# A change to a kernel

A Trainium2 kernel in raw Bass. Each change is traced through the code before it is run; then its result is given, and at the end why.

## The reference

~~~python
import numpy as np
import jax
import jax.numpy as jnp
def _softmax(x, axis=-1):
    return jax.nn.softmax(x, axis=axis)
def _gelu(x):
    return jax.nn.gelu(x, approximate=True)
def _silu(x):
    return jax.nn.silu(x)
def _sigmoid(x):
    return jax.nn.sigmoid(x)
def _layernorm(x, axis=-1, eps=1e-05):
    m = jnp.mean(x, axis=axis, keepdims=True)
    v = jnp.var(x, axis=axis, keepdims=True)
    return (x - m) / jnp.sqrt(v + eps)
def _scatter_add(tgt, idx, src, axis=0):
    return tgt.at[idx].add(src)
def _segment_sum(src, seg, n):
    return jax.ops.segment_sum(src, seg, n)
kernel_name = 'mk_prb_d1_jaxref_r2_24aaca'
def setup_inputs(seed: int=0):
    np.random.seed(seed)
    _w = jnp.asarray
    def _L0_attn_setup():
        import jax, jax.numpy as jnp
        import numpy as np
        EMB = 512
        HEADS = 16
        HEAD_DIM = EMB // HEADS
        key = jax.random.key(seed)
        ks = jax.random.split(key, 5)
        B, N = (2, 1024)
        x = jax.random.normal(ks[0], (B, N, EMB), dtype=jnp.float32)
        lim_qkv = 1.0 / np.sqrt(EMB)
        qkv_w = jax.random.uniform(ks[1], (3 * EMB, EMB), minval=-lim_qkv, maxval=lim_qkv, dtype=jnp.float32)
        qkv_b = jax.random.uniform(ks[2], (3 * EMB,), minval=-lim_qkv, maxval=lim_qkv, dtype=jnp.float32)
        proj_w = jax.random.uniform(ks[3], (EMB, EMB), minval=-lim_qkv, maxval=lim_qkv, dtype=jnp.float32)
        proj_b = jax.random.uniform(ks[4], (EMB,), minval=-lim_qkv, maxval=lim_qkv, dtype=jnp.float32)
        return {'x': x, 'qkv_w': qkv_w, 'qkv_b': qkv_b, 'proj_w': proj_w, 'proj_b': proj_b}
    _L0_attn_in = _L0_attn_setup()
    def _L0_ffn_setup():
        import jax, jax.numpy as jnp
        import numpy as np
        TOP_K = 2
        key = jax.random.key(seed)
        ks = jax.random.split(key, 6)
        B, S, D, E = (8, 2048, 512, 8)
        s = 1.0 / np.sqrt(D)
        return {'x': jax.random.normal(ks[0], (B, S, D), dtype=jnp.float32), 'Wr': jax.random.normal(ks[1], (D, E), dtype=jnp.float32) * s, 'br': jnp.zeros((E,), dtype=jnp.float32), 'W1': jax.random.normal(ks[2], (E, D, D), dtype=jnp.float32) * s, 'b1': jnp.zeros((E, D), dtype=jnp.float32), 'W2': jax.random.normal(ks[3], (E, D, D), dtype=jnp.float32) * s, 'b2': jnp.zeros((E, D), dtype=jnp.float32)}
    _L0_ffn_in = _L0_ffn_setup()
    _d = {'L0_attn_x': _L0_attn_in['x'], 'L0_attn_qkv_w': _L0_attn_in['qkv_w'], 'L0_attn_qkv_b': _L0_attn_in['qkv_b'], 'L0_attn_proj_w': _L0_attn_in['proj_w'], 'L0_attn_proj_b': _L0_attn_in['proj_b'], 'L0_ffn_Wr': _L0_ffn_in['Wr'], 'L0_ffn_br': _L0_ffn_in['br'], 'L0_ffn_W1': _L0_ffn_in['W1'], 'L0_ffn_b1': _L0_ffn_in['b1'], 'L0_ffn_W2': _L0_ffn_in['W2'], 'L0_ffn_b2': _L0_ffn_in['b2']}
    _x0 = _d['L0_attn_x']
    _d['L0_attn_x'] = jax.random.normal(jax.random.fold_in(jax.random.key(seed), 1), (4, 2048, 512), dtype=_x0.dtype)
    del _x0
    return _d
def reference(L0_attn_x, L0_attn_qkv_w, L0_attn_qkv_b, L0_attn_proj_w, L0_attn_proj_b, L0_ffn_Wr, L0_ffn_br, L0_ffn_W1, L0_ffn_b1, L0_ffn_W2, L0_ffn_b2):
    def _L0_attn_ref(x, qkv_w, qkv_b, proj_w, proj_b):
        import jax, jax.numpy as jnp
        import numpy as np
        EMB = 512
        HEADS = 16
        HEAD_DIM = EMB // HEADS
        B, N, C = x.shape
        scale = HEAD_DIM ** (-0.5)
        qkv = jnp.einsum('bnc,dc->bnd', x, qkv_w) + qkv_b
        qkv = qkv.reshape(B, N, 3, HEADS, HEAD_DIM).transpose(2, 0, 3, 1, 4)
        q, k, v = (qkv[0], qkv[1], qkv[2])
        attn = jnp.einsum('bhqd,bhkd->bhqk', q, k) * scale
        attn = jax.nn.softmax(attn, axis=-1)
        out = jnp.einsum('bhqk,bhkd->bhqd', attn, v)
        out = out.transpose(0, 2, 1, 3).reshape(B, N, C)
        return jnp.einsum('bnc,dc->bnd', out, proj_w) + proj_b
    def _L0_ffn_ref(x, Wr, br, W1, b1, W2, b2):
        import jax, jax.numpy as jnp
        import numpy as np
        TOP_K = 2
        k = TOP_K
        scores0 = x[:, 0, :] @ Wr + br
        _, idx = jax.lax.top_k(scores0, k)
        W1g, b1g = (W1[idx], b1[idx])
        W2g, b2g = (W2[idx], b2[idx])
        h = jnp.einsum('bsd,bkde->bkse', x, W1g) + b1g[:, :, None, :]
        h = jax.nn.gelu(h, approximate=False)
        o = jnp.einsum('bkse,bkef->bksf', h, W2g) + b2g[:, :, None, :]
        return jnp.sum(o, axis=1) / k
    x = L0_attn_x
    xn = _layernorm(x, axis=-1)
    x = x + _L0_attn_ref(xn, L0_attn_qkv_w, L0_attn_qkv_b, L0_attn_proj_w, L0_attn_proj_b) + _L0_ffn_ref(xn, L0_ffn_Wr, L0_ffn_br, L0_ffn_W1, L0_ffn_b1, L0_ffn_W2, L0_ffn_b2)
    return x
_drawn_inputs = setup_inputs
def setup_inputs(seed=0):
    import zlib
    import numpy as np
    out = dict(_drawn_inputs(seed))
    spreads = {'L0_ffn_br': (0.0, 0.1), 'L0_ffn_b1': (0.0, 0.1), 'L0_ffn_b2': (0.0, 0.1)}
    factors = {'L0_attn_qkv_w': 3.531, 'L0_attn_qkv_b': 4.175, 'L0_attn_proj_b': 3.037}
    for name, (base, spread) in spreads.items():
        noise = np.random.default_rng([zlib.crc32(name.encode()), seed]).standard_normal(out[name].shape)
        drawn = base * np.exp(spread * noise) if base else spread * noise
        out[name] = jnp.asarray(drawn.astype(out[name].dtype))
    for name, factor in factors.items():
        out[name] = (out[name] * factor).astype(out[name].dtype)
    return out
~~~

## The kernel

This version passes the check below. Parts that the changes do not touch are left out, as marked.

~~~python
import concourse.bass as bass
from concourse import mybir
from contextlib import ExitStack
F32 = mybir.dt.float32
F32R = mybir.dt.float32r
U32 = mybir.dt.uint32
ALU = mybir.AluOpType
ACT = mybir.ActivationFunctionType
AX = mybir.AxisListType
P = 128
B, N, C = 4, 2048, 512
H, D = 16, 32
E = 8
EPS = 1e-5
SCALE = float(D) ** -0.5
CC = C // P
TOK = 512
NCH = N // TOK
TT = TOK // P
HQ = H // 4
NQ = B * HQ
KT = N // P
def since(base, count):
    return base + max(count, 0)
def dense_stage(nc, x, x0, wqkvT, qk_bT, v_b, wr, br, w1, b1T, w2, b2, proj_b, qh_d, ql_d, kh_d, kl_d, v_d, y_d):
    NW = 3 * C
    WP = 2 * C
    ORDER = ["qk"] * 8 + ["v"] * 4 + ["h", "h", "t"] * 4
    PER = {k: ORDER.count(k) for k in ("qk", "v", "h", "t")}
    ctx = ExitStack()
    with ctx:
        def sb(name, shape, dt):
            return ctx.enter_context(nc.sbuf_tensor(name, shape, dt))
        def sem(name):
            return ctx.enter_context(nc.semaphore(name))
# ... lines 36 to 72 left out
        rot = [ctx.enter_context(nc.psum_tensor(f"rot{i}", [P, 512], F32)) for i in range(4)]
        acc = [ctx.enter_context(nc.psum_tensor(f"acc{i}", [P, 512], F32)) for i in range(TT)]
# ... lines 75 to 93 left out
        NPRE = CC * NW // WP
        NEXP = 2 * 2 * CC * C // WP
# ... lines 96 to 114 left out
        with nc.Block() as block:
# ... lines 116 to 194 left out
            def _(pool):
                pool.memset(ident[:, :], 0.0).then_inc(zeroed, 1)
                pool.wait_ge(zeroed, 1)
                pool.affine_select(out=ident[:, :], in_=ident[:, :], compare_op=ALU.not_equal, fill=1.0, base=0,
                                   pattern=[[-1, P]], channel_multiplier=1).then_inc(ident_ok, 1)
                def inverse_deviation(rows, cols, count):
                    pool.wait_ge(var_ready, count)
                    pool.tensor_tensor(rstd[0:rows, 0:cols], var_eps[0:rows, 0:cols], minus_half[0:rows, 0:cols],
                                       ALU.pow).then_inc(rstd_done, 1)
                pool.memset(minus_half[:, :], -0.5).then_inc(zeroed, 1)
                pool.wait_ge(zeroed, 2)
                inverse_deviation(B, 1, 1)
                inverse_deviation(P, TT, 2)
                def turn(b, last):
                    for i in range(NCH):
                        if not (last and i == NCH - 1):
                            inverse_deviation(P, TT, b * NCH + i + 3)
                        for j in range(8):
                            n = i * 8 + j
                            pool.wait_ge(h_hi_done, b * NCH * 8 + n + 1)
                            pool.wait_ge(*used_hidden(b, i, j))
                            pool.tensor_tensor(h_lo[:, n % 2, :], h_f[:, n % 2, :], h_hi[:, n % 2, :].bitcast(F32),
                                               ALU.subtract).then_inc(h_lo_done, 1)
                        for t in range(TT):
                            n = i * TT + t
                            if n == 0:
                                pool.wait_ge(bias_done, b + 1)
                            pool.wait_ge(y_added, b * NCH * TT + n + 1)
                            pool.tensor_tensor(y_out[:, t % 2, :], y_out[:, t % 2, :], y_bias[:, :], ALU.add).then_inc(y_done, 1)
                turn(0, False)
                with pool.Fori(1, B - 1) as b:
                    turn(b, False)
                turn(B - 1, True)
            @block.scalar
            def _(act):
                loaded = [0, 0]
                for k in range(NPRE):
                    loaded[k % 2] += 16 * (2 if (k * WP) % NW + WP > NW else 1)
                    act.wait_ge(stage_ld[k % 2], loaded[k % 2])
                    act.activation(wq_flat[0][:, k * WP:(k + 1) * WP], stage[:, k % 2, :], ACT.Copy).then_inc(w_hi_done, 1)
                def transposed_hi(b, n, s, t):
                    act.wait_ge(ready["t"], b * NCH * TT + n + 1)
                    act.activation(xnT_hi[:, s, :, t * P:(t + 1) * P],
                                   rot[bank_of_t(n)][:, :].rearrange("p (c n) -> p c n", n=P), ACT.Copy).then_inc(t_hi, 1)
                for t in range(TT):
                    transposed_hi(0, t, 0, t)
                def turn(b, last):
                    for i in range(NCH):
                        for m in range(8):
                            n = i * 8 + m
                            act.wait_ge(ready["qk"], b * NCH * 8 + n + 1)
                            if n == 0:
                                act.wait_ge(const_ld, 80)
                            act.wait_ge(qk_st[m % 2], since(b * NCH * 4 * 32, (n // 2) * 32))
                            act.activation(qk_hi[:, m % 2, :], rot[m % 4][:, :], ACT.Identity,
                                           bias=qk_bias[:, m:m + 1]).then_inc(qk_hi_done, 1)
                            if i == 0:
                                act.wait_ge(stage_ld[m % 2], loaded[m % 2] + 16 * (NEXP // 2 * b + m // 2 + 1))
                                act.wait_ge(o_ready, b * NCH * TT)
                                act.activation(we_flat[0][:, m * WP:(m + 1) * WP], stage[:, m % 2, :], ACT.Copy,
                                               scale=0.5 if m // 2 % 2 else 1.0).then_inc(w_hi_done, 1)
                        for j in range(8):
                            n = i * 8 + j
                            if n == 0:
                                act.wait_ge(b1_ld, b * 32 + 32)
                            act.wait_ge(ready["h"], b * NCH * 8 + n + 1)
                            act.wait_ge(h_lo_done, since(b * NCH * 8, n - 1))
                            act.activation(h_f[:, j % 2, :], rot[bank_of_h(j)][:, :], ACT.Gelu,
                                           bias=b1_sb[:, j // 4, j % 4:j % 4 + 1]).then_inc(gelu_done, 1)
                            if j % 2 and not (last and i == NCH - 1):
                                transposed_hi(b, i * TT + TT + j // 2, (i + 1) % 2, j // 2)
                turn(0, False)
                with act.Fori(1, B - 1) as b:
                    turn(b, False)
                turn(B - 1, True)
# ... lines 270 to 369 left out
            def _(pe):
# ... lines 371 to 394 left out
                def turn(b, last):
                    for i in range(NCH):
                        s = i % 2
                        pe.wait_ge(t_hi, b * NCH * TT + (i + 1) * TT)
                        pe.wait_ge(t_lo, b * NCH * TT + (i + 1) * TT)
                        if i == 0:
                            pe.wait_ge(w_lo_done, b * NEXP + NPRE)
                        u = 0
                        for m in range(8):
                            if m > 0:
                                pe.wait_ge(*used_bank(b, i, u, last))
                            cols = slice(m * P, (m + 1) * P)
                            split_product(rot[u % 4][:, :], [((wq_hi[:, c, cols], wq_lo[:, c, cols]), (xnT_hi[:, s, c, :], xnT_lo[:, s, c, :]))
                                                             for c in range(CC)], True, True).then_inc(ready["qk"], 1)
                            u += 1
                        for t in range(TT):
                            pe.wait_ge(*used_bank(b, i, u, last))
                            rows = slice(t * P, (t + 1) * P)
                            split_product(rot[u % 4][:, :], [((xnT_hi[:, s, c, rows], xnT_lo[:, s, c, rows]), (wq_hi[:, c, 2 * C:], wq_lo[:, c, 2 * C:]))
                                                             for c in range(CC)], True, True).then_inc(ready["v"], 1)
                            u += 1
                        for j in range(9):
                            if j < 8:
                                if i == 0:
                                    pe.wait_ge(w_lo_done, b * NEXP + NPRE + (j // 4 + 1) * 4)
                                pe.wait_ge(*used_bank(b, i, u, last))
                                e, cols = j // 4, slice(j % 4 * P, (j % 4 + 1) * P)
                                split_product(rot[u % 4][:, :], [((we_hi[:, e, 0, c, cols], we_lo[:, e, 0, c, cols]), (xnT_hi[:, s, c, :], xnT_lo[:, s, c, :]))
                                                                 for c in range(CC)], True, True).then_inc(ready["h"], 1)
                                u += 1
                            if j % 2 and j < 8:
                                if not (last and i == NCH - 1):
                                    pe.wait_ge(*used_bank(b, i, u, last))
                                    transpose_tile(b, i * TT + TT + j // 2, j // 2)
                                u += 1
                            if j > 0:
                                k = j - 1
                                pe.wait_ge(h_hi_done, b * NCH * 8 + i * 8 + k + 1)
                                pe.wait_ge(h_lo_done, b * NCH * 8 + i * 8 + k + 1)
                                for t in range(TT):
                                    if k == 0:
                                        pe.wait_ge(y_added, since(b * NCH * TT, i * TT + t + 1 - TT))
                                    rows = slice(t * P, (t + 1) * P)
                                    op = split_product(acc[t][:, :], [((h_hi[:, k % 2, rows], h_lo[:, k % 2, rows]),
                                                                       (we_hi[:, k // 4, 1, k % 4, :], we_lo[:, k // 4, 1, k % 4, :]))],
                                                       k == 0, k == 7)
                                    if k == 7:
                                        op.then_inc(o_ready, 1)
                                if k < 7:
                                    op.then_inc(h_used, 1)
# ... lines 445 to 448 left out
def attention_stage(nc, qh_d, ql_d, kh_d, kl_d, v_d, o_d):
    R = 3 * D
    QC = N // TOK
    UN = 4 * TT * (N // 512)
    PR = KT // 2
    ctx = ExitStack()
    with ctx:
        def sb(name, shape, dt):
            return ctx.enter_context(nc.sbuf_tensor(name, shape, dt))
        def sem(name):
            return ctx.enter_context(nc.semaphore(name))
        k_x = [sb(f"k_x{i}", [R + 1, 4, N], F32R) for i in range(2)]
        q_x = [sb(f"q_x{i}", [R + 1, 4, TOK], F32R) for i in range(QC)]
        v_sb = [sb(f"v_sb{i}", [P, KT, P], F32) for i in range(2)]
        p_sb = sb("p_sb", [P, 4, 4, TOK], F32)
        p_pair = sb("p_pair", [P, 2, 4, TOK], F32)
        ones = sb("ones", [P, D], F32)
        ident = sb("ident_b", [P, P], F32)
# ... lines 467 to 470 left out
        sum_raw = sb("sum_raw", [P, TOK], F32)
        o_inv = sb("o_inv", [P, TOK], F32)
        o_out = sb("o_out", [P, TOK], F32)
        st_ps = ctx.enter_context(nc.psum_tensor("st_ps", [P, 2, 2, TOK], F32))
        mx_ps = [ctx.enter_context(nc.psum_tensor(f"mx_ps{i}", [P, 512], F32)) for i in range(2)]
        o_ps = ctx.enter_context(nc.psum_tensor("o_ps", [P, TOK], F32))
        sum_ps = ctx.enter_context(nc.psum_tensor("sum_ps", [P, TOK], F32))
        k_ld = [sem(f"k_ld{i}") for i in range(2)]
        q_ld = [sem(f"q_ld{i}") for i in range(QC)]
# ... lines 480 to 483 left out
        pv_done, sum_done = sem("pv_done"), sem("sum_done")
        exp_done, o_copied, sum_copied, shift_done = sem("exp_done"), sem("o_copied"), sem("sum_copied"), sem("shift_done")
        unit_done, max_done, inv_done, o_done = sem("unit_done"), sem("max_done"), sem("inv_done"), sem("o_done")
        pair_done = sem("pair_done")
        G = 2 * QC
        TURNS = NQ // 2
        def units_of(kt):
            return range(min(5 * kt, UN), min(5 * kt + 5, UN))
        with nc.Block() as block:
            @block.sync
            def _(sp):
                def load_keys(it, u):
                    for part, src in enumerate((kh_d, kh_d, kl_d)):
                        sp.dma_start(k_x[u][part * D:(part + 1) * D, :, :].bitcast(F32),
                                     src[it, :, :].rearrange("(h d) n -> d h n", d=D)).then_inc(k_ld[u], 16)
                def load_values(it, u):
                    sp.dma_start(v_sb[u][:, :, :], v_d[it, :, :, :]).then_inc(v_ld[u], 16)
                def load_queries(it, qc):
                    for part, src in enumerate((qh_d, ql_d, qh_d)):
                        sp.dma_start(q_x[qc][part * D:(part + 1) * D, :, :].bitcast(F32),
                                     src[it, :, qc * TOK:(qc + 1) * TOK].rearrange("(h d) n -> d h n", d=D)).then_inc(q_ld[qc], 16)
                def load_shift(count, qc):
                    sp.wait_ge(shift_done, count)
                    sp.dma_start(q_x[qc][R:R + 1, :, :].bitcast(F32),
                                 shift[:, :].bitcast(F32)).then_inc(shift_ld, 16)
                def store_group(turn0, it, qc, count):
                    dst = o_d[it, :, qc * TOK:(qc + 1) * TOK]
                    sp.lower_val(dst.offset * 4)
                    sp.wait_ge(o_done, count)
                    sp.dma_start(dst, o_out[:, :]).then_inc(o_st, 16)
                load_keys(0, 0)
                for qc in range(QC):
                    load_queries(0, qc)
                load_values(0, 0)
                load_shift(1, 0)
                def turn(L, first, last):
                    for g in range(G):
                        u, qc = g // QC, g % QC
                        it, more = L * 2 + u, not (last and u == 1)
                        if qc == 0 and more:
                            sp.wait_ge(pv_done, L * G * KT + g * KT)
                            load_keys(it + 1 if isinstance(it, int) else it + 1, 1 - u)
                            load_values(it + 1, 1 - u)
                        if qc > 0 and more:
                            sp.wait_ge(st_ready, L * G * 2 * KT + g * 2 * KT)
                            load_queries(it + 1, qc - 1)
                        if qc == 0 and not (first and u == 0):
                            sp.wait_ge(st_ready, L * G * 2 * KT + g * 2 * KT)
                            load_queries(it, QC - 1)
                        if not (last and g == G - 1):
                            load_shift(L * G + g + 2, (qc + 1) % QC)
                        if not (first and g == 0):
                            store_group(L, it - 1 if qc == 0 else it, (qc - 1) % QC, L * G + g)
                turn(0, True, False)
                with sp.Fori(1, TURNS - 1) as L:
                    turn(L, False, False)
                turn(TURNS - 1, False, True)
                store_group(0, NQ - 1, QC - 1, NQ * QC)
                sp.wait_ge(o_st, NQ * QC * 16)
            @block.gpsimd
            def _(pool):
                pool.memset(ident[:, :], 0.0).then_inc(zeroed, 1)
                pool.wait_ge(zeroed, 1)
                pool.affine_select(out=ident[:, :], in_=ident[:, :], compare_op=ALU.not_equal, fill=1.0, base=0,
                                   pattern=[[-1, P]], channel_multiplier=1).then_inc(ident_ok, 1)
                def turn(L):
                    for g in range(G):
                        for i in range(PR):
                            pool.wait_ge(exp_done, L * G * 2 * KT + g * 2 * KT + 4 * i + 4)
                            pool.wait_ge(sum_done, since(L * G * PR, g * PR + i - 1))
                            pool.tensor_tensor(p_pair[:, i % 2, :, :], p_sb[:, 2 * i % 4, :, :], p_sb[:, (2 * i + 1) % 4, :, :],
                                               ALU.add).then_inc(pair_done, 1)
                turn(0)
                with pool.Fori(1, TURNS) as L:
                    turn(L)
            @block.scalar
            def _(act):
                def turn_shift(count):
                    act.wait_ge(rows_ready, count)
                    if not (isinstance(count, int) and count == 1):
                        act.wait_ge(shift_ld, (count - 1) * 16)
                    act.activation(shift[:, :], mx_ps[0][0:4 * TT, 0:P], ACT.Copy, scale=-1.0).then_inc(shift_done, 1)
                def copy_o(count):
                    act.wait_ge(pv_done, count * KT)
                    act.wait_ge(o_done, count - 1)
                    act.activation(o_raw[:, :], o_ps[:, :], ACT.Copy).then_inc(o_copied, 1)
                def copy_sum(count):
                    act.wait_ge(sum_done, count * PR)
                    act.wait_ge(inv_done, count - 1)
                    act.activation(sum_raw[:, :], sum_ps[:, :], ACT.Copy).then_inc(sum_copied, 1)
                turn_shift(1)
                def turn(L, first, last):
                    for g in range(G):
                        for kt in range(KT):
                            n = g * KT + kt
                            for p in range(2):
                                act.wait_ge(st_ready, L * G * 2 * KT + 2 * n + p + 1)
                                act.wait_ge(pv_done, since(L * G * KT, n - 3))
                                act.wait_ge(pair_done, since(L * G * PR, (n - 4) // 2 + 1))
                                act.activation(p_sb[:, kt % 4, 2 * p:2 * p + 2, :], st_ps[:, p, :, :], ACT.Exp,
                                               scale=SCALE).then_inc(exp_done, 1)
                                if kt == 14 and p == 0 and not (last and g == G - 1):
                                    turn_shift(L * G + g + 2)
                            if kt == 0 and not (first and g == 0):
                                copy_o(L * G + g)
                            if kt == 2 and not (first and g == 0):
                                copy_sum(L * G + g)
                turn(0, True, False)
                with act.Fori(1, TURNS - 1) as L:
                    turn(L, False, False)
                turn(TURNS - 1, False, True)
                copy_o(NQ * QC)
                copy_sum(NQ * QC)
            @block.vector
            def _(dve):
                def unit(base, n):
                    dve.wait_ge(unit_ready, base + n + 1)
                    dve.reduce_max(unit_max[:, n // 4, n % 4:n % 4 + 1], mx_ps[n % 2][:, :], AX.X).then_inc(unit_done, 1)
                def rows(base, count):
                    dve.wait_ge(unit_done, base + UN)
                    dve.wait_ge(rows_ready, count - 1)
                    dve.reduce_max(row_max[:, :], unit_max[:, :, :], AX.X).then_inc(max_done, 1)
                def normalise(count):
                    dve.wait_ge(sum_copied, count)
                    dve.wait_ge(o_done, count - 1)
                    dve.reciprocal(o_inv[:, :], sum_raw[:, :]).then_inc(inv_done, 1)
                    dve.wait_ge(inv_done, count)
                    dve.wait_ge(o_copied, count)
                    dve.wait_ge(o_st, (count - 1) * 16)
                    dve.tensor_tensor(o_out[:, :], o_raw[:, :], o_inv[:, :], ALU.mult).then_inc(o_done, 1)
                for i in range(2):
                    dve.memset(k_x[i][R:R + 1, :, :].bitcast(F32), 1.0).then_inc(ones_ok, 1)
                dve.memset(ones[:, :], 1.0).then_inc(ones_ok, 1)
                for n in range(UN):
                    unit(0, n)
                rows(0, 1)
                def turn(L, first, last):
                    for g in range(G):
                        for kt in range(KT):
                            if not (last and g == G - 1):
                                base = (L * G + g + 1) * UN
                                for n in units_of(kt):
                                    if n == 0:
                                        dve.wait_ge(max_done, L * G + g + 1)
                                    unit(base, n)
                                if UN - 1 in units_of(kt):
                                    rows(base, L * G + g + 2)
                            if kt == 13 and not (first and g == 0):
                                normalise(L * G + g)
                turn(0, True, False)
                with dve.Fori(1, TURNS - 1) as L:
                    turn(L, False, False)
                turn(TURNS - 1, False, True)
                normalise(NQ * QC)
            @block.tensor
            def _(pe):
                def unit(base, n, u, qc):
                    h, t, kc = n // (4 * TT), n // 4 % TT, n % 4
                    if n >= 2:
                        pe.wait_ge(unit_done, base + n - 1)
                    pe.matmul(mx_ps[n % 2][:, :], q_x[qc][0:R, h, t * P:(t + 1) * P], k_x[u][0:R, h, kc * 512:(kc + 1) * 512],
                              start=True, stop=True).then_inc(unit_ready, 1)
                def turn_rows(count):
                    pe.wait_ge(max_done, count)
                    pe.transpose(mx_ps[0][0:4 * TT, 0:P], row_max[:, :], ident[:, :]).then_inc(rows_ready, 1)
                def values(L, n, u, kt):
                    pe.wait_ge(exp_done, L * G * 2 * KT + 2 * n + 2)
                    for h in range(4):
                        rows = slice(h * D, (h + 1) * D)
                        op = pe.matmul(o_ps[rows, :], v_sb[u][:, kt, rows], p_sb[:, kt % 4, h, :], start=(kt == 0), stop=(kt == KT - 1))
                    op.then_inc(pv_done, 1)
                def sums(L, g, i):
                    pe.wait_ge(pair_done, L * G * PR + g * PR + i + 1)
                    for h in range(4):
                        op = pe.matmul(sum_ps[h * D:(h + 1) * D, :], ones[:, :], p_pair[:, i % 2, h, :], start=(i == 0), stop=(i == PR - 1))
                    op.then_inc(sum_done, 1)
                pe.wait_ge(ident_ok, 1)
                pe.wait_ge(ones_ok, 3)
                pe.wait_ge(k_ld[0], 48)
                pe.wait_ge(q_ld[0], 48)
                for n in range(UN):
                    unit(0, n, 0, 0)
                turn_rows(1)
                def turn(L, first, last):
                    for g in range(G):
                        u, qc = g // QC, g % QC
                        nu, nq = (g + 1) % G // QC, (g + 1) % QC
                        more = not (last and g == G - 1)
                        def next_units(ns):
                            for n in ns:
                                if n == 0:
                                    pe.wait_ge(q_ld[nq], (L * 2 + u + 1 + (1 if qc == QC - 1 else 0)) * 48)
                                    pe.wait_ge(k_ld[nu], (L + 1 + (1 if g == G - 1 else 0)) * 48)
                                    pe.wait_ge(shift_done, L * G + g + 1)
                                unit((L * G + g + 1) * UN, n, nu, nq)
                        for kt in range(KT):
                            ns = units_of(kt) if more else []
                            for p in range(2):
                                if kt == 0 and p == 0:
                                    pe.wait_ge(shift_ld, (L * G + g + 1) * 16)
                                pe.wait_ge(exp_done, since(L * G * 2 * KT, 2 * (g * KT + kt) + p - 1))
                                for h in (2 * p, 2 * p + 1):
                                    op = pe.matmul(st_ps[:, p, h % 2, :], k_x[u][:, h, kt * P:(kt + 1) * P], q_x[qc][:, h, :],
                                                   start=True, stop=True)
                                op.then_inc(st_ready, 1)
                                if kt == 14 and p == 0 and more:
                                    turn_rows(L * G + g + 2)
                                next_units(ns[0:1] if p == 0 else ns[1:3])
                            if kt > 0:
                                if kt == 1:
                                    pe.wait_ge(v_ld[u], (L + 1) * 16)
                                    if not (first and g == 0):
                                        pe.wait_ge(o_copied, L * G + g)
                                values(L, g * KT + kt - 1, u, kt - 1)
                            elif not (first and g == 0):
                                values(L, g * KT - 1, (g - 1) % G // QC, KT - 1)
                            next_units(ns[3:4])
                            if kt % 2 == 0:
                                if kt >= 4:
                                    if kt == 4 and not (first and g == 0):
                                        pe.wait_ge(sum_copied, L * G + g)
                                    sums(L, g, kt // 2 - 2)
                                elif not (first and g == 0):
                                    sums(L, g - 1, PR - 2 + kt // 2)
                            next_units(ns[4:5])
                turn(0, True, False)
                with pe.Fori(1, TURNS - 1) as L:
                    turn(L, False, False)
                turn(TURNS - 1, False, True)
                values(TURNS - 1, G * KT - 1, 1, KT - 1)
                sums(TURNS - 1, G - 1, PR - 2)
                sums(TURNS - 1, G - 1, PR - 1)
def output_stage(nc, proj_wT, o_d, y_d, out):
    NC2 = B * NCH
    ctx = ExitStack()
    with ctx:
        def sb(name, shape, dt):
            return ctx.enter_context(nc.sbuf_tensor(name, shape, dt))
        def sem(name):
            return ctx.enter_context(nc.semaphore(name))
# ... lines 724 to 730 left out
        ps = [ctx.enter_context(nc.psum_tensor(f"ps{i}", [P, 512], F32)) for i in range(8)]
# ... lines 732 to 735 left out
        hi_done, lo_done, prod_done, sum_done = sem("hi_done"), sem("lo_done"), sem("prod_done"), sem("out_added")
        with nc.Block() as block:
            @block.sync
            def _(sp):
                sp.dma_start(w_f[:, :, :], proj_wT.rearrange("(c p) n -> p c n", p=P)).then_inc(w_ld, 16)
                def load(b, i, s):
                    sp.dma_start(o_in[:, s, :, :], o_d[bass.ds(b * HQ, HQ), :, i * TOK:(i + 1) * TOK].rearrange("q p n -> p q n")).then_inc(o_ld[s], 16)
                    sp.dma_start(y_in[:, s, :, :], y_d[bass.ds(b * N + i * TOK, TOK), :].rearrange("(t p) n -> p t n", p=P)).then_inc(y_ld[s], 16)
                for i in range(3):
                    load(0, i, i)
                def turn(b, first, last):
                    for i in range(NCH):
                        n = i + 3
                        if not (last and n >= NCH):
                            if not (first and n < 4):
                                sp.wait_ge(out_st[n % 4], b * 16 + n // 4 * 16)
                            load(b + n // 4, n % 4, n % 4)
                        sp.wait_ge(sum_done, b * NCH * TT + (i + 1) * TT)
                        sp.dma_start(out[bass.ds(b * N + i * TOK, TOK), :].rearrange("(t p) n -> p t n", p=P), y_in[:, i, :, :]).then_inc(out_st[i], 16)
                turn(0, True, False)
                with sp.Fori(1, B - 1) as b:
                    turn(b, False, False)
                turn(B - 1, False, True)
                for s in range(4):
                    sp.wait_ge(out_st[s], B * 16)
            @block.scalar
            def _(act):
                act.wait_ge(w_ld, 16)
                act.activation(w_hi[:, :, :], w_f[:, :, :], ACT.Copy).then_inc(w_hi_done, 1)
                def turn(b):
                    for i in range(NCH):
                        act.wait_ge(o_ld[i], b * 16 + 16)
                        act.wait_ge(prod_done, since(b * NCH * TT, (i - 1) * TT))
                        for c in range(CC):
                            act.activation(o_hi[:, i % 2, c, :], o_in[:, i, c, :], ACT.Copy).then_inc(hi_done, 1)
                turn(0)
                with act.Fori(1, B) as b:
                    turn(b)
            @block.vector
            def _(dve):
                dve.wait_ge(w_hi_done, 1)
                dve.tensor_tensor(w_lo[:, :, :], w_f[:, :, :], w_hi[:, :, :].bitcast(F32), ALU.subtract).then_inc(w_lo_done, 1)
                def split(b, i):
                    dve.wait_ge(prod_done, since(b * NCH * TT, (i - 1) * TT))
                    for c in range(CC):
                        dve.wait_ge(hi_done, b * NCH * CC + i * CC + c + 1)
                        dve.tensor_tensor(o_lo[:, i % 2, c, :], o_in[:, i % 4, c, :], o_hi[:, i % 2, c, :].bitcast(F32),
                                          ALU.subtract).then_inc(lo_done, 1)
                split(0, 0)
                def turn(b, last):
                    for i in range(NCH):
                        if not (last and i == NCH - 1):
                            split(b, i + 1)
                        dve.wait_ge(y_ld[i], b * 16 + 16)
                        for t in range(TT):
                            n = i * TT + t
                            dve.wait_ge(prod_done, b * NCH * TT + n + 1)
                            dve.tensor_tensor(y_in[:, i, t, :], ps[n % 8][:, :], y_in[:, i, t, :], ALU.add).then_inc(sum_done, 1)
                turn(0, False)
                with dve.Fori(1, B - 1) as b:
                    turn(b, False)
                turn(B - 1, True)
            @block.tensor
            def _(pe):
                pe.wait_ge(w_lo_done, 1)
                def turn(b):
                    for i in range(NCH):
                        pe.wait_ge(lo_done, b * NCH * CC + (i + 1) * CC)
                        for t in range(TT):
                            n = i * TT + t
                            pe.wait_ge(sum_done, since(b * NCH * TT, n - 7))
                            rows = slice(t * P, (t + 1) * P)
                            for c in range(CC):
                                pe.matmul(ps[n % 8][:, :], o_hi[:, i % 2, c, rows], w_hi[:, c, :], start=(c == 0), stop=False)
                                pe.matmul(ps[n % 8][:, :], o_hi[:, i % 2, c, rows], w_lo[:, c, :], start=False, stop=False)
                                op = pe.matmul(ps[n % 8][:, :], o_lo[:, i % 2, c, rows], w_hi[:, c, :], start=False, stop=(c == CC - 1))
                            op.then_inc(prod_done, 1)
                turn(0)
                with pe.Fori(1, B) as b:
                    turn(b)
def block_kernel(nc, x, qkv_wT, qk_bT, v_b, proj_wT, proj_b, wr, br, w1, b1T, w2, b2, out):
    def scratch(name, shape):
        return nc.dram_tensor(name, shape, F32, kind="Internal").ap()
# ... lines 819 to 827 left out
def kernel(**inputs):
# ... lines 829 to 848 left out
    args = [nc.dram_tensor(k, v.shape, mybir.dt.from_np(v.dtype), kind="ExternalInput").ap() for k, v in arrays.items()]
    args.append(nc.dram_tensor("out", (B, N, C), F32, kind="ExternalOutput").ap())
# ... lines 851 to 854 left out
~~~

## The check

Each version is built for the chip and then run in the instruction-level simulator with its race detector on. The run must end, and the outputs must be finite and agree with the reference within bounds. A version can fail by a data race, a semaphore race, a deadlock, NaN or inf, wrong values, a read of memory that it has not written, or a refusal by the build. The simulator fills memory that was never written with NaN and refuses most reads of bytes that still belong to an earlier tile.

## Change 1, to the kernel above

~~~diff
--- before.py
+++ after.py
@@ -451,6 +451,11 @@
     QC = N // TOK
     UN = 4 * TT * (N // 512)
     PR = KT // 2
+    SLOTS = 8
+    AHEAD = 13
+    ADDS = [0, 1, "four", 2, 3, 4, 5, "four", 6, 7]
+    PARTS = [(3, 1, 7), (4, 0, 9), (5, 1, 11), (8, 1, 15), (9, 0, 17), (10, 1, 19)]
+    NA, NS = len(ADDS), len(PARTS)
     ctx = ExitStack()
     with ctx:
         def sb(name, shape, dt):
@@ -460,7 +465,7 @@
         k_x = [sb(f"k_x{i}", [R + 1, 4, N], F32R) for i in range(2)]
         q_x = [sb(f"q_x{i}", [R + 1, 4, TOK], F32R) for i in range(QC)]
         v_sb = [sb(f"v_sb{i}", [P, KT, P], F32) for i in range(2)]
-        p_sb = sb("p_sb", [P, 4, 4, TOK], F32)
+        p_sb = sb("p_sb", [P, SLOTS, 4, TOK], F32)
         p_pair = sb("p_pair", [P, 2, 4, TOK], F32)
         ones = sb("ones", [P, D], F32)
         ident = sb("ident_b", [P, P], F32)
@@ -487,8 +492,23 @@
         pair_done = sem("pair_done")
         G = 2 * QC
         TURNS = NQ // 2
+        def places(kt):
+            if kt == AHEAD - 1:
+                return (1, 1, 1, 0)
+            if kt == AHEAD:
+                return (0, 0, 1, 1)
+            if kt % 2 == 0:
+                return (1, 1, 1, 2 if kt in (2, 6, 10) else 1)
+            return (0, 1, 1, 2)
+        FIRST = sum(sum(places(kt)) for kt in range(AHEAD, KT))
         def units_of(kt):
-            return range(min(5 * kt, UN), min(5 * kt + 5, UN))
+            at = sum(sum(places(j)) for j in range(AHEAD, kt)) if kt >= AHEAD else FIRST + sum(sum(places(j)) for j in range(kt))
+            out = []
+            for count in places(kt):
+                out.append(list(range(at, at + count)))
+                at += count
+            return out
+        assert units_of(AHEAD - 1)[-2][-1] == UN - 1
         with nc.Block() as block:
             @block.sync
             def _(sp):
@@ -530,10 +550,10 @@
                         if qc == 0 and not (first and u == 0):
                             sp.wait_ge(st_ready, L * G * 2 * KT + g * 2 * KT)
                             load_queries(it, QC - 1)
+                        if not (first and g == 0):
+                            store_group(L, it - 1 if qc == 0 else it, (qc - 1) % QC, L * G + g)
                         if not (last and g == G - 1):
                             load_shift(L * G + g + 2, (qc + 1) % QC)
-                        if not (first and g == 0):
-                            store_group(L, it - 1 if qc == 0 else it, (qc - 1) % QC, L * G + g)
                 turn(0, True, False)
                 with sp.Fori(1, TURNS - 1) as L:
                     turn(L, False, False)
@@ -548,10 +568,18 @@
                                    pattern=[[-1, P]], channel_multiplier=1).then_inc(ident_ok, 1)
                 def turn(L):
                     for g in range(G):
-                        for i in range(PR):
+                        for n, i in enumerate(ADDS):
+                            done = L * G * NA + g * NA + n
+                            if i == "four":
+                                pool.wait_ge(pair_done, done)
+                                pool.tensor_tensor(p_pair[:, 1, :, :], p_pair[:, 0, :, :], p_pair[:, 1, :, :], ALU.add).then_inc(pair_done, 1)
+                                continue
                             pool.wait_ge(exp_done, L * G * 2 * KT + g * 2 * KT + 4 * i + 4)
-                            pool.wait_ge(sum_done, since(L * G * PR, g * PR + i - 1))
-                            pool.tensor_tensor(p_pair[:, i % 2, :, :], p_sb[:, 2 * i % 4, :, :], p_sb[:, (2 * i + 1) % 4, :, :],
+                            if i in (2, 6):
+                                pool.wait_ge(pair_done, done)
+                            else:
+                                pool.wait_ge(sum_done, since(L * G * NS, g * NS + {0: -1, 1: 0, 3: 1, 4: 2, 5: 3, 7: 4}[i]))
+                            pool.tensor_tensor(p_pair[:, i % 2, :, :], p_sb[:, 2 * i % SLOTS, :, :], p_sb[:, (2 * i + 1) % SLOTS, :, :],
                                                ALU.add).then_inc(pair_done, 1)
                 turn(0)
                 with pool.Fori(1, TURNS) as L:
@@ -568,8 +596,8 @@
                     act.wait_ge(o_done, count - 1)
                     act.activation(o_raw[:, :], o_ps[:, :], ACT.Copy).then_inc(o_copied, 1)
                 def copy_sum(count):
-                    act.wait_ge(sum_done, count * PR)
-                    act.wait_ge(inv_done, count - 1)
+                    act.wait_ge(sum_done, count * NS)
+                    act.wait_ge(inv_done, (count - 1) * 4)
                     act.activation(sum_raw[:, :], sum_ps[:, :], ACT.Copy).then_inc(sum_copied, 1)
                 turn_shift(1)
                 def turn(L, first, last):
@@ -578,15 +606,16 @@
                             n = g * KT + kt
                             for p in range(2):
                                 act.wait_ge(st_ready, L * G * 2 * KT + 2 * n + p + 1)
-                                act.wait_ge(pv_done, since(L * G * KT, n - 3))
-                                act.wait_ge(pair_done, since(L * G * PR, (n - 4) // 2 + 1))
-                                act.activation(p_sb[:, kt % 4, 2 * p:2 * p + 2, :], st_ps[:, p, :, :], ACT.Exp,
+                                act.wait_ge(pv_done, since(L * G * KT, n - SLOTS + 1))
+                                old = n - SLOTS
+                                act.wait_ge(pair_done, since(L * G * NA, old // KT * NA + ADDS.index(old % KT // 2) + 1 if old >= 0 or not first else 0))
+                                act.activation(p_sb[:, kt % SLOTS, 2 * p:2 * p + 2, :], st_ps[:, p, :, :], ACT.Exp,
                                                scale=SCALE).then_inc(exp_done, 1)
-                                if kt == 14 and p == 0 and not (last and g == G - 1):
+                                if kt == AHEAD and p == 0 and not (last and g == G - 1):
                                     turn_shift(L * G + g + 2)
                             if kt == 0 and not (first and g == 0):
                                 copy_o(L * G + g)
-                            if kt == 2 and not (first and g == 0):
+                            if kt == 3 and not (first and g == 0):
                                 copy_sum(L * G + g)
                 turn(0, True, False)
                 with act.Fori(1, TURNS - 1) as L:
@@ -603,11 +632,14 @@
                     dve.wait_ge(unit_done, base + UN)
                     dve.wait_ge(rows_ready, count - 1)
                     dve.reduce_max(row_max[:, :], unit_max[:, :, :], AX.X).then_inc(max_done, 1)
+                def invert(count, part):
+                    cols = slice(part * P, (part + 1) * P)
+                    if part == 0:
+                        dve.wait_ge(sum_copied, count)
+                        dve.wait_ge(o_done, count - 1)
+                    dve.reciprocal(o_inv[:, cols], sum_raw[:, cols]).then_inc(inv_done, 1)
                 def normalise(count):
-                    dve.wait_ge(sum_copied, count)
-                    dve.wait_ge(o_done, count - 1)
-                    dve.reciprocal(o_inv[:, :], sum_raw[:, :]).then_inc(inv_done, 1)
-                    dve.wait_ge(inv_done, count)
+                    dve.wait_ge(inv_done, count * 4)
                     dve.wait_ge(o_copied, count)
                     dve.wait_ge(o_st, (count - 1) * 16)
                     dve.tensor_tensor(o_out[:, :], o_raw[:, :], o_inv[:, :], ALU.mult).then_inc(o_done, 1)
@@ -617,23 +649,32 @@
                 for n in range(UN):
                     unit(0, n)
                 rows(0, 1)
+                for n in range(FIRST):
+                    if n == 0:
+                        dve.wait_ge(max_done, 1)
+                    unit(UN, n)
                 def turn(L, first, last):
                     for g in range(G):
                         for kt in range(KT):
-                            if not (last and g == G - 1):
-                                base = (L * G + g + 1) * UN
-                                for n in units_of(kt):
+                            ahead = 2 if kt >= AHEAD else 1
+                            if not (last and g + ahead >= G):
+                                base = (L * G + g + ahead) * UN
+                                for n in sum(units_of(kt), []):
                                     if n == 0:
-                                        dve.wait_ge(max_done, L * G + g + 1)
+                                        dve.wait_ge(max_done, L * G + g + 2)
                                     unit(base, n)
-                                if UN - 1 in units_of(kt):
+                                if kt == AHEAD - 1:
                                     rows(base, L * G + g + 2)
-                            if kt == 13 and not (first and g == 0):
+                            if 4 <= kt < 8 and not (first and g == 0):
+                                invert(L * G + g, kt - 4)
+                            if kt == 8 and not (first and g == 0):
                                 normalise(L * G + g)
                 turn(0, True, False)
                 with dve.Fori(1, TURNS - 1) as L:
                     turn(L, False, False)
                 turn(TURNS - 1, False, True)
+                for part in range(4):
+                    invert(NQ * QC, part)
                 normalise(NQ * QC)
             @block.tensor
             def _(pe):
@@ -653,9 +694,10 @@
                         op = pe.matmul(o_ps[rows, :], v_sb[u][:, kt, rows], p_sb[:, kt % 4, h, :], start=(kt == 0), stop=(kt == KT - 1))
                     op.then_inc(pv_done, 1)
                 def sums(L, g, i):
-                    pe.wait_ge(pair_done, L * G * PR + g * PR + i + 1)
+                    adds, slot, _ = PARTS[i]
+                    pe.wait_ge(pair_done, L * G * NA + g * NA + adds)
                     for h in range(4):
-                        op = pe.matmul(sum_ps[h * D:(h + 1) * D, :], ones[:, :], p_pair[:, i % 2, h, :], start=(i == 0), stop=(i == PR - 1))
+                        op = pe.matmul(sum_ps[h * D:(h + 1) * D, :], ones[:, :], p_pair[:, slot, h, :], start=(i == 0), stop=(i == NS - 1))
                     op.then_inc(sum_done, 1)
                 pe.wait_ge(ident_ok, 1)
                 pe.wait_ge(ones_ok, 3)
@@ -664,21 +706,30 @@
                 for n in range(UN):
                     unit(0, n, 0, 0)
                 turn_rows(1)
+                pe.wait_ge(q_ld[1], 48)
+                pe.wait_ge(shift_done, 1)
+                for n in range(FIRST):
+                    unit(UN, n, 0, 1)
                 def turn(L, first, last):
                     for g in range(G):
                         u, qc = g // QC, g % QC
-                        nu, nq = (g + 1) % G // QC, (g + 1) % QC
-                        more = not (last and g == G - 1)
-                        def next_units(ns):
+                        def next_units(kt, ns):
+                            ahead = 2 if kt >= AHEAD else 1
+                            nu, nq = (g + ahead) % G // QC, (g + ahead) % QC
+                            if last and g + ahead >= G:
+                                return
                             for n in ns:
                                 if n == 0:
-                                    pe.wait_ge(q_ld[nq], (L * 2 + u + 1 + (1 if qc == QC - 1 else 0)) * 48)
-                                    pe.wait_ge(k_ld[nu], (L + 1 + (1 if g == G - 1 else 0)) * 48)
-                                    pe.wait_ge(shift_done, L * G + g + 1)
-                                unit((L * G + g + 1) * UN, n, nu, nq)
+                                    pe.wait_ge(q_ld[nq], (L * 2 + (g + ahead) // QC + 1) * 48)
+                                    pe.wait_ge(k_ld[nu], (L + 1 + (g + ahead) // G) * 48)
+                                    pe.wait_ge(shift_done, L * G + g + 2)
+                                unit((L * G + g + ahead) * UN, n, nu, nq)
                         for kt in range(KT):
-                            ns = units_of(kt) if more else []
+                            ns = units_of(kt)
+                            if kt == AHEAD and not (last and g == G - 1):
+                                turn_rows(L * G + g + 2)
                             for p in range(2):
+                                next_units(kt, ns[p])
                                 if kt == 0 and p == 0:
                                     pe.wait_ge(shift_ld, (L * G + g + 1) * 16)
                                 pe.wait_ge(exp_done, since(L * G * 2 * KT, 2 * (g * KT + kt) + p - 1))
@@ -686,9 +737,7 @@
                                     op = pe.matmul(st_ps[:, p, h % 2, :], k_x[u][:, h, kt * P:(kt + 1) * P], q_x[qc][:, h, :],
                                                    start=True, stop=True)
                                 op.then_inc(st_ready, 1)
-                                if kt == 14 and p == 0 and more:
-                                    turn_rows(L * G + g + 2)
-                                next_units(ns[0:1] if p == 0 else ns[1:3])
+                            next_units(kt, ns[2])
                             if kt > 0:
                                 if kt == 1:
                                     pe.wait_ge(v_ld[u], (L + 1) * 16)
@@ -697,22 +746,22 @@
                                 values(L, g * KT + kt - 1, u, kt - 1)
                             elif not (first and g == 0):
                                 values(L, g * KT - 1, (g - 1) % G // QC, KT - 1)
-                            next_units(ns[3:4])
-                            if kt % 2 == 0:
-                                if kt >= 4:
-                                    if kt == 4 and not (first and g == 0):
+                            next_units(kt, ns[3])
+                            for i, (_, _, at) in enumerate(PARTS):
+                                if at == kt:
+                                    if i == 0 and not (first and g == 0):
                                         pe.wait_ge(sum_copied, L * G + g)
-                                    sums(L, g, kt // 2 - 2)
-                                elif not (first and g == 0):
-                                    sums(L, g - 1, PR - 2 + kt // 2)
-                            next_units(ns[4:5])
+                                    sums(L, g, i)
+                                elif at == kt + KT and not (first and g == 0):
+                                    sums(L, g - 1, i)
                 turn(0, True, False)
                 with pe.Fori(1, TURNS - 1) as L:
                     turn(L, False, False)
                 turn(TURNS - 1, False, True)
                 values(TURNS - 1, G * KT - 1, 1, KT - 1)
-                sums(TURNS - 1, G - 1, PR - 2)
-                sums(TURNS - 1, G - 1, PR - 1)
+                for i in range(NS):
+                    if PARTS[i][2] >= KT:
+                        sums(TURNS - 1, G - 1, i)
 def output_stage(nc, proj_wT, o_d, y_d, out):
     NC2 = B * NCH
     ctx = ExitStack()
~~~

### Trace

1. The diff, hunk by hunk.
- New constants: `SLOTS = 8`, `AHEAD = 13`, `ADDS` (10 entries), `PARTS` (6 entries), `NA`, `NS`.
- `p_sb` grows from 4 to 8 slots.
- `places`, `FIRST` and `units_of` are rewritten, with an assert.
- sync: `store_group` moves ahead of `load_shift`.
- gpsimd: ten adds per group in `p_pair`, with new waits on `sum_done` and `pair_done`.
- scalar: `copy_sum` counts `NS` and 4; the exp writes `kt % SLOTS` with new waits; `turn_shift` moves to kt 13 and `copy_sum` to kt 3.
- vector: `invert` in four parts, a prologue of `FIRST` units, units up to two groups ahead.
- tensor: `sums` reads through `PARTS`; `next_units` takes `kt`; `turn_rows` moves to the start of kt 13. In `values` only context lines appear.

2. Space. Per partition: `k_x` 64 KiB, `q_x` 32, `v_sb` 16, `p_sb` 64, `p_pair` 16, so 192 KiB. `sum_raw`, `o_inv`, `o_out` add 6 KiB, `ones` and `ident` 640 bytes. Lines 467 to 470 are left out; from their uses, `o_raw` is about 2 KiB and `unit_max`, `row_max`, `shift` under 1 KiB. About 201.5 KiB, against the roughly 208 KiB usable that the Trainium skill's SBUF page gives. It fits.

3. Unit counts. UN = 4·4·4 = 64. kt 13 places 2, kt 14 and 15 place 4 each, so FIRST = 10. kt 0..11: three evens of 4, three of 5, six odds of 4 = 51; kt 12 places 3. 10 + 51 + 3 = 64, and `units_of(12)[-2]` is [63], so the assert holds.

4. Can unit 0 of a later group overwrite `mx_ps[0]` too early? At kt 13 of group g, `turn_rows(L * G + g + 2)` waits `max_done`, which follows `unit_done >= base + UN`. Unit 0 then waits `shift_done` L*G+g+2, the ACT copy out of that bank. Unit 1 uses bank 1, whose unit 63 was reduced before `max_done`. For n >= 2, `base + n - 1` covers the bank. The prologue has `shift_done` 1 and DVE's `max_done` 1. Ordered.

5. Are queries and keys present for units two groups ahead? Group 4's unit 0 is issued at g=2, kt 13: `q_ld[0] >= 96`, loaded in sync iteration 1; `k_ld[1] >= 48`, loaded in iteration 0. At g=6: `q_ld[0] >= 144` from iteration 5, `k_ld[0] >= 96` from iteration 4, which waits `pv_done` 64. At g=7, group 9 needs `q_ld[1] >= 144`, from iteration 6. In the last turn `g + ahead >= G` skips on both PE and DVE. The overwrites follow `st_ready` for g*2*KT, after the final use of that query tile. No hole.

6. Does storing before loading the shift make a cycle? Iteration g waits `o_done` = g, given by `normalise` at DVE kt 8, which needs `sum_copied` (ACT kt 3) and `o_copied` (ACT kt 0). The shift of g+2 is produced at ACT kt 13, and `turn_shift` needs the previous `shift_ld`, issued in iteration g-1. `copy_sum` needs part 5, on PE at the end of kt 3, which precedes everything waiting on it. No cycle.

7. Pool adds. Adds 0, 1, "four" put tiles 0..3 in slot 1, read by part 0 after 3 adds. Then 2 in slot 0 (part 1), 3 in slot 1 (part 2), 4, 5, "four" in slot 1 (part 3), 6 in slot 0 (part 4), 7 in slot 1 (part 5). All eight pairs are summed once. Overwrites: i=0 waits part 4 of the previous group (-1), i=1 part 5 (0), i=3 part 0 (1), i=4 part 1 (2), i=5 part 2 (3), i=7 part 3 (4). For i = 2 and 6 slot 0's reader is "four", covered by `pair_done, done`. At L >= 1, g = 0 the -1 clamps to 0, stricter: it waits part 5 at PE kt 3, which needs exps only of kt 2 and earlier, and those do not need this add. Closed.

8. ACT's wait before exp n: old = n-8, `pair_done` at the index of pair old//2. For n=8: `ADDS.index(0)+1` = 1; n=12: index of 2 is 3, so 4. For L >= 1 with n=0: -10+5+1 = -4, clamped to base, all earlier adds; add 7 needs part 3, on PE at kt 15, already issued before st of kt 0. `pv_done` clamps to base as well, met by `values(L, g * KT - 1, ...)` at PE kt 0, which waits only for earlier exps. No hang.

9. `invert`: four increments per count, `normalise` waits `count * 4`, `copy_sum` waits `(count - 1) * 4`; part 0 waits `o_done, count - 1` before `o_inv` is rewritten. The tail runs parts 0..3 and then `normalise`. Consistent.

10. Which slot does the value product read? ACT now writes `p_sb[:, kt % SLOTS, 2 * p:2 * p + 2, :]`, that is kt % 8. The line in `values` stays `p_sb[:, kt % 4, h, :]`. By hand: kt 0..3 write and read slots 0..3, correct. kt=4 writes slot 4, but `values` reads slot 0, still holding kt 0's exponentials. kt 5, 6, 7 read those of 1, 2, 3. kt 8..11 write and read slots 0..3, correct. kt 12..15 write slots 4..7 and read slots 0..3, holding 8..11. So half the key tiles multiply `v_sb[u][:, kt, rows]` by another tile's weights. Pool reads `2 * i % SLOTS`, so the denominators are right while the numerators are not.

11. Does the stale read also race? `values(4)` reads slot 0 after `exp_done` >= 10, well after exp 0. The next writer of slot 0 is exp 8, whose direct `pv_done` wait is only 1. It also waits `st_ready` 17, incremented by the kt 8 score matmul, issued after `values(6)`. The TensorE page states that matmuls start and complete in program order, so that increment follows the reads of `values(4)`. Likewise `values(7)` (kt 8) precedes st of kt 11, and `values(15)`, issued at kt 0 of the next group after its scores, precedes st of kt 3, which exp 19 of slot 3 awaits. The read is ordered, written and finite, so neither a race nor NaN follows.

12. Weighing. Counts, banks, loads and space hold on the printed lines; `split_product` and other omitted pieces are not altered. What remains is certain on every schedule: `values` indexes modulo 4 where the exponentials are stored modulo 8. The weights are sharp (enlarged `qkv_w`), so pairing half the keys with other keys' weights should move the attention output far from the reference. A race report at exp 8 is the lesser possibility, should the detector not credit PE order. The forecast is a run that ends with finite, wrong outputs.

Verdict before the run: it gives wrong values (chance of passing: 2 in 100).

### Result

The version gave wrong values.

~~~text
output 0 (4, 2048, 512): relative error 5.589e-01 (under 2e-2 is asked for); farthest at (0, 768, 45): -0.5256227254867554 for -6.391175270080566
~~~

## Trying a fix

Step 10 found it: output 0's relative error of 5.589e-01 is `values` reading `p_sb[:, kt % 4, h, :]` while the exponentials go to `kt % SLOTS`. The value product must use the same modulus, 8; the Pool adds and the exp waits already do.

~~~diff
--- before.py
+++ after.py
@@ -692,5 +692,5 @@
                     for h in range(4):
                         rows = slice(h * D, (h + 1) * D)
-                        op = pe.matmul(o_ps[rows, :], v_sb[u][:, kt, rows], p_sb[:, kt % 4, h, :], start=(kt == 0), stop=(kt == KT - 1))
+                        op = pe.matmul(o_ps[rows, :], v_sb[u][:, kt, rows], p_sb[:, kt % SLOTS, h, :], start=(kt == 0), stop=(kt == KT - 1))
                     op.then_inc(pv_done, 1)
                 def sums(L, g, i):
~~~

With modulus 8 every value product reads its own tile's exponentials, after `exp_done` for both halves. ACT's wait for `pv_done` of n - 7 covers exactly the product of tile n - 8, so reuse of a slot is ordered. No count, wait or byte changes. The first run already ended without a race report, and the denominators were right by hand. The remaining risk is a second value error hidden by the large one, which looks small. Chance of passing: 95 in 100.

The patched version passed the check.

The run confirms that with `kt % SLOTS` in `values` the outputs agree and no race or hang appears; the patched version was not run on a chip. It cures the fault, adds no wait and gives nothing up. The forecast's "covers exactly the product of tile n - 8" fails for n below 7 in turns with L >= 1, where `since` clamps and asks for every product of the turns before.

## Why change 1 failed

The rule that decides comes from the code: writer and readers of a ring must use one modulus. Before change 1 `p_sb` had four slots, and the exp, both operands of the Pool add and the value product all indexed modulo 4, so the literal in `values` was right. A chip would compute the same wrong products, since the address is fixed in the instruction.

The trace in hindsight. Step 10 decided it, by running slots kt 0 to 15 on both sides. The failing run ended, so the clamped waits of steps 7 and 8 do not deadlock, and neither run reported the race that step 11 ruled out. The patched version shows that no second value fault beyond the check's bounds was hidden. Step 2 rested partly on left-out lines 467 to 470; the build accepted the space.

To carry over. When a change deepens a ring buffer, list every reader and writer of it, including those in unchanged context lines, and check that each index uses the new depth.
